# A change to a kernel

A Trainium2 kernel in Tile. Each change is traced through the code before it is run; then its result is given, and at the end why.

## The inputs

From the reference program:

~~~python
kernel_name = 'mk_gps_d4_gnn_r8_0fbc34'
~~~

The reference program's inputs, by name, type and shape:

~~~text
x: float32 [1250, 512]
src: int32 [20000]
dst: int32 [20000]
L0_gnn_W: float32 [512, 512]
L0_gnn_b: float32 [512]
L0_mix_ln1_g: float32 [2, 512]
L0_mix_ln1_b: float32 [2, 512]
L0_mix_ln2_g: float32 [2, 512]
L0_mix_ln2_b: float32 [2, 512]
L0_mix_Wq: float32 [2, 512, 512]
L0_mix_bq: float32 [2, 512]
L0_mix_Wk: float32 [2, 512, 512]
L0_mix_bk: float32 [2, 512]
L0_mix_Wv: float32 [2, 512, 512]
L0_mix_bv: float32 [2, 512]
L0_mix_Wo: float32 [2, 512, 512]
L0_mix_bo: float32 [2, 512]
L0_mix_proj: float32 [2, 256, 64]
L0_mix_W1: float32 [2, 512, 2048]
L0_mix_b1: float32 [2, 2048]
L0_mix_W2: float32 [2, 2048, 512]
L0_mix_b2: float32 [2, 512]
L0_ffn_gate_w: float32 [8, 512]
L0_ffn_w1: float32 [8, 512, 128]
L0_ffn_b1: float32 [8, 128]
L0_ffn_w2: float32 [8, 128, 512]
L0_ffn_b2: float32 [8, 512]
L0_ffn_sw1: float32 [512, 512]
L0_ffn_sb1: float32 [512]
L0_ffn_sw2: float32 [512, 512]
L0_ffn_sb2: float32 [512]
L1_gnn_W_l: float32 [512, 512]
L1_gnn_b_l: float32 [512]
L1_gnn_W_r: float32 [512, 512]
L1_gnn_gamma: float32 [512]
L1_gnn_beta: float32 [512]
L1_mix_norm_w: float32 [1, 1, 512]
L1_mix_w_qkv: float32 [512, 1536]
L1_mix_mem_kv: float32 [2, 8, 64, 8]
L1_mix_w_out: float32 [512, 512]
L1_mix_b_out: float32 [512]
L1_mix_out_norm_w: float32 [1, 1, 512]
L1_ffn_gw1: float32 [512, 256]
L1_ffn_gb1: float32 [256]
L1_ffn_gw2: float32 [256, 8]
L1_ffn_gb2: float32 [8]
L1_ffn_we1: float32 [8, 512, 1024]
L1_ffn_be1: float32 [8, 1024]
L1_ffn_we2: float32 [8, 1024, 512]
L1_ffn_be2: float32 [8, 512]
L2_gnn_W1: float32 [512, 512]
L2_gnn_b1: float32 [512]
L2_gnn_W2: float32 [512, 512]
L2_gnn_b2: float32 [512]
L2_mix_Wqkv: float32 [1536, 512]
L2_mix_Wout: float32 [512, 512]
L2_mix_bout: float32 [512]
L2_ffn_gate_w: float32 [512, 8]
L2_ffn_w1: float32 [8, 512, 256]
L2_ffn_w2: float32 [8, 256, 256]
L2_ffn_w3: float32 [8, 256, 512]
L2_ffn_n1: float32 [8, 256]
L2_ffn_n2: float32 [8, 256]
L3_gnn_W: float32 [512, 512]
L3_gnn_b: float32 [512]
L3_mix_W_v: float32 [512, 512]
L3_mix_W_theta: float32 [512, 512]
L3_ffn_gate_w: float32 [8, 512]
L3_ffn_w1: float32 [8, 512, 256]
L3_ffn_b1: float32 [8, 256]
L3_ffn_w2: float32 [8, 256, 512]
L3_ffn_b2: float32 [8, 512]
~~~

## The kernel

This version passes the check below. Parts that the changes do not touch are left out, as marked.

~~~python
from contextlib import ExitStack
import concourse.bass as bass
import concourse.tile as tile
from concourse import mybir
from concourse._compat import with_exitstack
from concourse.masks import make_identity
F32 = mybir.dt.float32
F16 = mybir.dt.float16
BF16 = mybir.dt.bfloat16
I32 = mybir.dt.int32
AF = mybir.ActivationFunctionType
OP = mybir.AluOpType
AX = mybir.AxisListType
T = 1250
D = 512
P = 128
NT, TP = 10, 125
NC = D // P
CH = [(0, 500), (500, 500), (1000, 250)]
H, C = 8, 64
E = 8
NB = 256
NE = 20000
EC = NE // TP
# ... lines 25 to 44 left out
def gps_d4_kernel(ctx: ExitStack, tc: tile.TileContext, a: dict, out: bass.AP):
# ... lines 46 to 50 left out
    wpool = ctx.enter_context(tc.tile_pool(name="wpool", bufs=3))
    dram = ctx.enter_context(tc.tile_pool(name="dram", bufs=1, space=bass.MemoryType.DRAM))
    psum = ctx.enter_context(tc.tile_pool(name="psum", bufs=8, space=bass.MemoryType.PSUM))
    x = None
    AT = None
# ... lines 56 to 106 left out
    def copy(o, i):
        turn[0] += 1
        if turn[0] % 2:
            nc.vector.tensor_copy(o, i)
        else:
            nc.scalar.copy(o, i)
    def bank():
        return psum.tile([P, 512], F32, tag="ps", name="ps")
    def load_w(src, n=D, engine=None):
# ... lines 116 to 119 left out
    def row_bc(src, n=D):
        r = S.small.tile([P, D], F32, tag="row", name="row")
# ... lines 122 to 127 left out
    def tok(t):
        return slice(t * TP, (t + 1) * TP)
# ... lines 130 to 135 left out
    def transposed(src):
        ps = bank()
        for c in range(NC):
            nc.tensor.transpose(ps[:, tok(c)], src[:, fea(c)], ident[:TP, :TP])
        return ps[:, :NC * TP].rearrange("p (c t) -> p c t", t=TP)
    def ln_stats(src):
        st = S.small.tile([TP, NT, 6], F32, tag="st", name="st")
        mv = S.small.tile([TP, NT, 2], F32, tag="mv", name="mv")
        for t in range(NT):
            nc.vector.bn_stats(st[:, t, :], src[:, t, :])
# ... lines 146 to 148 left out
        nc.vector.reciprocal(rstd, rstd)
        return mv, rstd
    def ln_tile(o, src, mv, rstd, t):
        nc.vector.tensor_scalar(o, src[:, t, :], mv[:, t, 0:1], rstd[:, t:t + 1],
                                op0=OP.subtract, op1=OP.mult)
    def ln_one(o, src, t, between=lambda: None):
        st = S.small.tile([TP, 6], F32, tag="st1", name="st1", bufs=4)
        nc.vector.bn_stats(st, src[:, t, :])
# ... lines 157 to 160 left out
        nc.vector.reciprocal(mv[:, 2:3], mv[:, 2:3])
        nc.vector.tensor_scalar(o, src[:, t, :], mv[:, 0:1], mv[:, 2:3], op0=OP.subtract, op1=OP.mult)
        return mv
    def ln_both(pool):
        xn = nat(pool, "xn")
        xnT = trn(pool, "xnT")
        mv, rstd = ln_stats(x)
        for t in range(NT):
            ln_tile(xn[:, t, :], x, mv, rstd, t)
            copy(xnT[:, :, tok(t)], transposed(xn[:, t, :]))
        return xn, xnT
    def ln_T(pool, src=None, gb=None):
        src = x if src is None else src
        xT = trn(pool, "xnT")
        mv, rstd = ln_stats(src)
        for t in range(NT):
            z = S.small.tile([TP, D], F32, tag="z", name="z")
            ln_tile(z, src, mv, rstd, t)
            ps = transposed(z)
            if gb is None:
                copy(xT[:, :, tok(t)], ps)
# ... lines 182 to 184 left out
    def ln_rows(pool, rows, then):
        xT = trn(pool, "xnT")
        for t in range(NT):
# ... lines 188 to 192 left out
            nc.vector.reciprocal(mv[:, 2:3], mv[:, 2:3])
            z = pool.tile([TP, D], F32, tag="z", name="z", bufs=5)
            nc.vector.tensor_scalar(z, x[:, t, :], mv[:, 0:1], mv[:, 2:3], op0=OP.subtract, op1=OP.mult)
            move(nc.sync, rows[tok(t), :], z)
            nc.scalar.copy(xT[:, :, tok(t)], transposed(z))
            then(xT, t)
        return xT
    def add_row(dst, row, engine=None):
        for t in range(NT):
            (engine or nc.gpsimd).tensor_tensor(dst[:, t, :], dst[:, t, :], row[:TP, :], op=OP.add)
    def add_to(dst, ps):
        nc.vector.tensor_tensor(dst, ps, dst, op=OP.add)
# ... lines 205 to 208 left out
    def top2(sc):
        r = []
        for i in range(2):
# ... lines 212 to 216 left out
            first = S.small.tile([TP, NT], F32, tag="first", name="first")
            nc.vector.tensor_reduce(first, eq, AX.X, OP.max)
            oh = S.small.tile([TP, NT, E], F32, tag=f"oh{i}", name=f"oh{i}")
            nc.vector.tensor_tensor(oh, rev, bc(first, E), op=OP.is_equal)
            r += [m, oh]
            if i == 0:
                rest = S.small.tile([TP, NT, E], F32, tag="rest", name="rest")
                nc.vector.scalar_tensor_tensor(rest, oh, -3e38, sc, op0=OP.mult, op1=OP.add)
                sc = rest
        return r
    def softmax8(lg):
# ... lines 228 to 230 left out
        nc.vector.tensor_tensor(s, lg, bc(m, E), op=OP.subtract)
        nc.scalar.activation(s, s, AF.Exp)
        nc.vector.tensor_reduce(m, s, AX.X, OP.add)
        nc.vector.reciprocal(m, m)
        nc.vector.tensor_tensor(s, s, bc(m, E), op=OP.mult)
        return s
    def choice_weights(m1, m2, soft):
        w1 = S.small.tile([TP, NT], F32, tag="w1", name="w1")
        w2 = S.small.tile([TP, NT], F32, tag="w2", name="w2")
        if soft:
            nc.vector.tensor_tensor(w2, m2, m1, op=OP.subtract)
            nc.scalar.activation(w2, w2, AF.Exp)
            nc.vector.tensor_scalar(w1, w2, 1.0, None, op0=OP.add)
            nc.vector.reciprocal(w1, w1)
            nc.vector.tensor_tensor(w2, w2, w1, op=OP.mult)
        else:
# ... lines 247 to 249 left out
            nc.vector.reciprocal(s, s)
# ... lines 251 to 253 left out
    def place(tmp, n_, m1, oh1, m2, oh2, soft=True, aside=lambda n: None):
# ... lines 255 to 263 left out
        ps = bank()
# ... lines 265 to 269 left out
        aside(3)
# ... lines 271 to 286 left out
        v.tensor_tensor(q[:, 0, :], end[:, 1, :], n[:, 1, :], op=OP.subtract)
        v.tensor_scalar(q[:, 0, :], q[:, 0, :], 2.0 * SL, None, op0=OP.mult)
        v.tensor_scalar(q[:, 1, :], n[:, 1, :], 2.0 * SL, None, op0=OP.mult)
        v.tensor_tensor(q[:, 2, :], end[:, 0, :], n[:, 0, :], op=OP.subtract)
# ... lines 291 to 297 left out
        slot = sm("r_slot", [TP, NT, E])
        v.tensor_tensor(slot, rank[:, :NT, :], q_(0), op=OP.add)
        v.tensor_tensor(slot, slot, single, op=OP.add)
# ... lines 301 to 320 left out
        ps = bank()
# ... lines 322 to 343 left out
        def weights():
            rest = sm("r_rest", [TP, 2, NT])
            v.tensor_copy(rest[:, 0, :], w1)
            v.tensor_copy(rest[:, 1, :], w2)
            piece = sm("r_piece", [TP, 3, 2, NT], BF16)
            for k in range(3):
                v.tensor_copy(piece[:, k], rest)
                if k < 2:
                    v.tensor_tensor(rest, rest, piece[:, k], op=OP.subtract)
# ... lines 353 to 362 left out
    class Experts:
        def __init__(self, pool, rows, idx, exi, weights, rare, ahead=2, bufs=6):
# ... lines 365 to 385 left out
        def start(self):
            for _ in range(self.ahead):
                self.fetch()
        def each(self, first, last):
            for n in range(first, last):
# ... lines 391 to 400 left out
    def by_feature(pool, xg):
        xgT = pool.tile([P, NC, 2 * SL], F32, tag="xgT", name="xgT", bufs=2)
        for j, g in enumerate(xg):
# ... lines 404 to 408 left out
    def put(pool, ps, i, scale, bias=None):
        y = pool.tile([SL, D], F32, tag="y", name="y", bufs=3)
        if bias is None:
            nc.scalar.mul(y, ps, scale)
        else:
            nc.vector.tensor_tensor(y, ps, bias, op=OP.add)
            nc.scalar.mul(y, y, scale)
        nc.scalar.dma_start(yd[i * SL:(i + 1) * SL, :], y)
    yd = dram.tile([NTI * SL, D], F32, name="yd")
    slots = [const.tile([TP, 2 * NT], I32, name=f"slots{n}") for n in range(4)]
    def arrive(pool, n, t, k):
# ... lines 420 to 422 left out
        tc.keep_in_program_order(nc.vector.tensor_tensor(x[:, t, :], x[:, t, :], y, op=OP.add))
    def arrive_normed(n, place, use):
        with tc.tile_pool(name="came", bufs=1) as pool:
# ... lines 426 to 430 left out
    class Gate:
# ... lines 432 to 434 left out
        def tile(self, xT, t):
            at = t % 4
            if at == 0:
                self.ps = bank()
            mm(self.ps[:E, tok(at)], [(self.gw[:, c, :], xT[:, c, tok(t)]) for c in range(self.kc)])
            if at == 3 or t == NT - 1:
                o = (t - at) * TP
                nc.vector.tensor_copy(self.T[:, o:o + (at + 1) * TP], self.ps[:E, :(at + 1) * TP])
        def logits(self):
            ps = bank()
            for t in range(NT):
                nc.tensor.transpose(ps[:TP, t * E:(t + 1) * E], self.T[:, tok(t)], ident[:E, :E])
# ... lines 447 to 449 left out
    def load_gate(src):
        k = src.shape[0] // P
        g = S.small.tile([P, NC, E], F32, tag="gw", name="gw")
        nc.sync.dma_start(g[:, :k, :], src.rearrange("(c p) e -> p c e", p=P))
        return g
    def expert_row(pool, src, e):
        r = pool.tile([P, D], F32, tag="erow", name="erow", bufs=3)
        nc.sync.dma_start(r, src[bass.ds(e, 1), :].to_broadcast([P, D]))
# ... lines 458 to 475 left out
    inv_in = None
    heavy = const.tile([1, 1], I32, name="heavy")
    EG = 10
    NEG = EC // EG
    adj = dram.tile([T * T + P, 1], F32, name="adj")
    class Graph:
        def __init__(self, pool, first, x):
            self.pool = pool
            self.next = 0
            nc.vector.tensor_scalar(first, x[:, 7:, :].rearrange("p t d -> p (t d)")[:, :T], 3e38, 0.0,
                                    op0=OP.is_gt, op1=OP.is_lt)
            for t in range(NT):
                move(nc.gpsimd, adj[t * TP * T:(t + 1) * TP * T, :].rearrange("(p d) o -> p (d o)", d=T), first)
            nc.gpsimd.dma_start(adj[T * T:T * T + TP, :], first[:, 0:1])
            n = RARE * SL // 8
            for k in range(8):
                r = (NTI - RARE) * SL + k * n
                nc.gpsimd.dma_start(yd[r:r + n, :], first[:n, :D])
            self.count = pool.tile([TP, EC], F32, name="count")
            self.cell = pool.tile([TP, EC], I32, name="cell")
        def start(self, z):
            pool = self.pool
            with tc.tile_pool(name="edges", bufs=1) as ep:
                half = EC // 2
                ei = ep.tile([half, 2, 2, TP], I32, name="ei")
                for k, n in enumerate(("src", "dst")):
# ... lines 502 to 505 left out
                self.keys = dram.tile([EC, TP], F32, name="keys")
                nc.sync.dma_start(self.keys.rearrange("(p c) e -> p (c e)", c=2), kf.rearrange("p c e -> p (c e)"))
# ... lines 508 to 517 left out
            nc.vector.tensor_scalar(self.off, self.key, self.waste, None, op0=OP.subtract)
# ... lines 519 to 524 left out
        def add(self):
# ... lines 526 to 530 left out
            row = pool.tile([TP, EG, TP], F32, tag="keyrow", name="keyrow", bufs=2)
            at = slice(g * EG, (g + 1) * EG)
            k = self.keys[at, :]
            row_in = bass.AP(tensor=k.tensor, offset=k.offset, ap=[[0, TP], [1, EG * TP]])
            move(nc.sync, row.rearrange("p j e -> p (j e)"), row_in)
            n = self.count[:, at]
            for j in range(EG):
                same = pool.tile([TP, TP], F32, tag="same", name="same", bufs=2)
                nc.vector.scalar_tensor_tensor(same, row[:, j, :], self.key[:, g * EG + j:g * EG + j + 1], self.mask,
                                               op0=OP.is_equal, op1=OP.mult, accum_out=n[:, j:j + 1])
            m = pool.tile([TP, EG], F32, tag="first", name="first", bufs=2)
# ... lines 542 to 546 left out
        def fetch(self, pool):
            nonlocal AT, inv_in
            ap = ctx.enter_context(tc.tile_pool(name="adjacency", bufs=1, side="right"))
            AT = ap.tile([TP, NT, T], BF16, name="AT")
            inv_in = ap.tile([P, T], F32, name="inv_in")
            self.into = pool.tile([TP, T], F32, name="into")
            for t in range(NT):
                at = pool.tile([TP, T], F32, tag="at", name="at", bufs=2)
                move(nc.gpsimd, at, adj[t * TP * T:(t + 1) * TP * T, :].rearrange("(p d) o -> p (d o)", d=T))
                nc.vector.tensor_copy(AT[:, t, :], at)
# ... lines 557 to 561 left out
        def degrees(self):
# ... lines 563 to 565 left out
            nc.tensor.transpose(ps[:1, :TP], most, ident[:TP, :TP])
            one = S.small.tile([1, 1], F32, tag="one", name="one")
            nc.vector.tensor_reduce(one, ps[:1, :TP], AX.X, OP.max)
            nc.vector.tensor_scalar(heavy, one, 256.0, None, op0=OP.is_gt)
            ps = bank()
            for d in range(NT):
                mm(ps[:TP, d:d + 1], [(self.into[:, tok(d)], ones[:TP, 0:1])])
            nc.vector.tensor_copy(degI, ps[:TP, :NT])
            for c0, cn in CH:
# ... lines 575 to 592 stand in the diff
        return ps[:TP, :]
    def gather_T(f, c0, cn, rows):
        ps = bank()
        mm(ps[:, :cn], [(rows[:, s, k, fea(f)], AT[:, s, c0:c0 + cn]) for s in range(NT) for k in range(3)])
        return ps[:, :cn]
    def over(rows, by_node, use):
# ... lines 599 to 607 stand in the diff
                                          .rearrange("(p d) o -> p (d o)", d=T)[:, c0:c0 + cn])
                        lo = pool.tile([TP, 500], BF16, tag="lo", name="lo", bufs=2)
                        nc.vector.tensor_tensor(lo[:, :cn], at[:, :cn], AT[:, s, c0:c0 + cn], op=OP.subtract)
                        for k in range(3):
                            flags = dict(start=(s == 0 and k == 0), stop=(s == NT - 1 and k == 2))
                            if by_node:
                                for (_, o), b in zip(ds, ps):
                                    nc.tensor.matmul(b[:TP, :], lo[:, o:o + TP], rows[:, s, k, :], **flags)
                            else:
                                for f, b in enumerate(ps):
                                    nc.tensor.matmul(b[:, :cn], rows[:, s, k, fea(f)], lo[:, :cn], **flags)
                    if by_node:
                        for (d, _), b in zip(ds, ps):
                            use(d, b[:TP, :])
                    else:
                        for f, b in enumerate(ps):
                            use(f, c0, cn, b[:, :cn])
    soon = {}
    def gained(xT, t, ps, gb):
        g, b, k = gb
        for c in range(NC):
            if c % 2:
                nc.scalar.activation(xT[:, c, tok(t)], ps[:, c, :], AF.Identity, bias=col(b, k + c), scale=col(g, k + c))
            else:
                nc.vector.tensor_scalar(xT[:, c, tok(t)], ps[:, c, :], col(g, k + c), col(b, k + c),
                                        op0=OP.mult, op1=OP.add)
    def l0_front(pool, x0, xn, hs):
# ... lines 635 to 638 left out
        before = None
        for t in range(NT + 1):
            if t < NT:
                mv = ln_one(xn[:, t, :], x0, t)
# ... lines 643 to 645 left out
                nc.vector.reciprocal(r[:, 1:2], r[:, 1:2])
                z = S.small.tile([TP, D], F32, tag="z", name="z")
                nc.vector.tensor_scalar(z, xn[:, t, :], r[:, 1:2], None, op0=OP.mult)
                xnT = S.small.tile([P, NC, TP], F32, tag="xnTt", name="xnTt")
                nc.scalar.copy(xnT, transposed(xn[:, t, :]))
                gained(yT, t, transposed(z), ("L0_mix_ln1_g", "L0_mix_ln1_b", 0))
                nc.gpsimd.tensor_tensor(xn[:, t, :], xn[:, t, :], bo[:TP, :], op=OP.add)
            if before is not None:
                u, m = before
                ps = bank()
                mm(ps[:TP, :], [(m[:, c, :], w[:, c, :]) for c in range(NC)])
                nc.vector.tensor_tensor(hs[:, u, :], ps[:TP, :], b[:TP, :], op=OP.add)
            before = t, xnT
        return yT, z
# ... lines 660 to 676 stand in the diff
        if yT is None:
            yT = ln_T(pool, xm, ("L0_mix_ln1_g", "L0_mix_ln1_b", 4 * i))
            add_row(xm, row_bc(a["L0_mix_bo"][i]), nc.vector)
        pj = S.small.tile([P, NB], F32, tag="pj", name="pj", bufs=1)
        nc.sync.dma_start(pj[0:C, :], a["L0_mix_proj"][i])
        nc.sync.dma_start(pj[C:P, :], a["L0_mix_proj"][i])
        cx = pool.tile([P, H, 2, C + 1], F32, tag="cx", name="cx")
        def proj_T(w, c, c0, cn, o, b):
            ps = bank()
            mm(ps[:, :cn], [(w[:, k, fea(c)], yT[:, k, c0:c0 + cn]) for k in range(NC)])
            nc.vector.tensor_scalar(o, ps[:, :cn], col(b, 4 * i + c), NORM, op0=OP.add, op1=OP.mult)
        with tc.tile_pool(name=f"kv{i}", bufs=1) as kp:
            v = kp.tile([TP, NT, H, C + 1], F32, tag="v", name="v")
# ... lines 690 to 692 left out
            wk = load_w(a["L0_mix_Wk"][i])
            tiny = S.small.tile([P, P], F32, tag="tiny", name="tiny", bufs=1)
            nc.vector.memset(tiny, 1e-4 * RATIO)
            floor = kp.tile([P, H, C + 1], F32, tag="floor", name="floor")
            def values():
                for t in range(NT):
                    ps = bank()
                    mm(ps[:TP, :], [(yT[:, c, tok(t)], wv[:, c, :]) for c in range(NC)])
# ... lines 701 to 706 left out
            def keys(c):
                kT = kp.tile([P, T], F32, tag="kT", name="kT", bufs=2)
                for c0, cn in CH:
                    proj_T(wk, c, c0, cn, kT[:, c0:c0 + cn], "L0_mix_bk")
                half = S.small.tile([TP, NT, 2], F32, tag="half", name="half")
                ps = bank()
                for c0, cn in CH:
                    sq = kp.tile([P, 500], F32, tag="sq", name="sq", bufs=2)
                    nc.scalar.activation(sq[:, :cn], kT[:, c0:c0 + cn], AF.Square)
                    for t, o in tiles_of(c0, cn):
                        mm(ps[:TP, 2 * t:2 * t + 2], [(sq[:, o:o + TP], halves)])
                nc.vector.tensor_copy(half, ps[:TP, :2 * NT].rearrange("p (t h) -> p t h", h=2))
                return kT, half
            def dashes(kT, low, t0):
                ex = kp.tile([TP, 2, 2, NB], F32, tag="ex", name="ex", bufs=7)
                ps = [bank() for _ in range(2)]
                for u in range(2):
                    for j in range(2):
                        hp = slice(j * C, (j + 1) * C)
                        mm(ps[j][:TP, u * NB:(u + 1) * NB], [(kT[hp, tok(t0 + u)], pj[hp, :])])
# ... lines 727 to 733 left out
            def weighted(c, low, half):
# ... lines 735 to 748 left out
                for j in range(2):
                    nc.scalar.activation(f[:, j, :], f[:, j, :], AF.Exp, bias=ng[:, j:j + 1], scale=-1.0)
                    w = kp.tile([TP, NT, C + 1], F32, tag=f"vw{j}", name=f"vw{j}", bufs=2)
# ... lines 752 to 754 left out
            class Context:
                def __init__(self, c, vw, ex):
                    self.c, self.vw, self.ex = c, vw, ex
                    self.ps = [bank() for _ in range(2)]
# ... lines 759 to 764 left out
                def end(self):
                    for j in range(2):
                        ct = kp.tile([C + 1, NB], F32, tag="ct", name="ct", bufs=2)
                        nc.scalar.copy(ct, self.ps[j][:C + 1, :NB])
# ... lines 769 to 777 left out
            aside()
            kT, half = keys(0)
            for c in range(NC):
# ... lines 781 to 788 left out
                aside()
# ... lines 790 to 792 left out
                if c + 1 < NC:
                    kT, half = keys(c + 1)
# ... lines 795 to 798 left out
        with tc.tile_pool(name=f"q{i}", bufs=1) as qp:
            wq = load_w(a["L0_mix_Wq"][i])
            wo = load_w(a["L0_mix_Wo"][i])
# ... lines 802 to 823 left out
            def mixed(t, qf):
                qfT = qp.tile([P, H, 2, TP], F32, tag="qfT", name="qfT", bufs=2)
                for h in range(0, H, 2):
                    ps = bank()
                    for k in range(4):
                        nc.tensor.transpose(ps[:, tok(k)], qf[:, h + k // 2, (k % 2) * P:(k % 2 + 1) * P],
# ... lines 830 to 834 left out
                for g in range(2):
# ... lines 836 to 841 left out
                    nc.vector.reciprocal(rd[:, 4 * g:4 * g + 4], pv[:, :, C])
# ... lines 843 to 845 left out
                copy(oT, transposed(ov.rearrange("p h c -> p (h c)")))
                ps = bank()
                mm(ps[:TP, :], [(oT[:, c, :], wo[:, c, :]) for c in range(NC)])
                add_to(xm[:, t, :], ps[:TP, :])
            before = None
            for c0, cn in CH:
# ... lines 852 to 856 left out
                for t, o in tiles_of(c0, cn):
# ... lines 858 to 860 left out
                    aside()
                    before = t, qf
            mixed(*before)
    def l0_mlp(pool, i, xm):
        yT = ln_T(pool, xm, ("L0_mix_ln2_g", "L0_mix_ln2_b", 4 * i))
        add_row(xm, row_bc(a["L0_mix_b2"][i]), nc.vector)
        with tc.tile_pool(name=f"mlp{i}", bufs=1) as mp:
# ... lines 868 to 872 left out
    def layer0_mixers():
# ... lines 874 to 876 left out
        with tc.tile_pool(name="l0a", bufs=1) as pool:
            xn = nat(pool, "xn")
            hs = nat(pool, "hs")
            with tc.tile_pool(name="l0n", bufs=1) as lp:
# ... lines 881 to 884 left out
                yT, z = l0_front(pool, x0, xn, hs)
                graph.start(z)
            for i in range(2):
                if i == 0:
                    l0_attention(pool, i, xn, yT, graph.add)
                else:
                    l0_attention(pool, i, xn)
                if i == 0:
                    while graph.next < NEG:
                        graph.add()
                    l0_mlp(pool, i, xn)
                else:
                    gscope.close()
                    x = ctx.enter_context(tc.tile_pool(name="rows", bufs=1, side="right")).tile([TP, NT, D], F32, name="x")
                    with tc.tile_pool(name="fetch", bufs=1) as fp:
                        graph.fetch(fp)
                        load_x(nc.gpsimd, x)
                        l0_mlp(pool, i, xn)
                        graph.degrees()
            with tc.tile_pool(name="gnn", bufs=1) as gp:
                l0_gnn(gp, hs, xn)
# ... lines 906 to 915 left out
    def layer0_ffn():
        DF = 128
        rows = dram.tile([T, D], F32, name="rows0")
        with tc.tile_pool(name="l0o", bufs=1) as op:
            def weights(e, n):
                w1 = op.tile([P, NC, DF], F32, tag="w1", name="w1", bufs=4)
                nc.sync.dma_start(w1, a["L0_ffn_w1"][bass.ds(e, 1), :, :].rearrange("o (c p) f -> p (o c) f", p=P))
                b1 = op.tile([P, 1], F32, tag="b1", name="b1", bufs=4)
                nc.sync.dma_start(b1, a["cols"][:, bass.ds(e + COL["L0_ffn_b1"], 1)])
                w2 = op.tile([P, D], F32, tag="w2", name="w2", bufs=4)
                nc.sync.dma_start(w2, a["L0_ffn_w2"][bass.ds(e, 1), :, :].rearrange("o f h -> f (o h)"))
# ... lines 927 to 930 left out
            def shared():
                hs = {}
                def hidden(c0, cn):
                    hs[c0] = op.tile([P, NC, 500], F32, tag="shT", name="shT", bufs=2)
                    for f in range(NC):
                        ps = bank()
                        mm(ps[:, :cn], [(sw1[:, c, fea(f)], xT[:, c, c0:c0 + cn]) for c in range(NC)])
                        nc.scalar.activation(hs[c0][:, f, :cn], ps[:, :cn], AF.Relu, bias=col("L0_ffn_sb1", f))
                        yield
                def output(c0, cn):
                    for t, o in tiles_of(c0, cn):
                        ps = bank()
                        mm(ps[:TP, :], [(hs[c0][:, k, o:o + TP], sw2[:, k, :]) for k in range(NC)])
# ... lines 944 to 948 left out
            def pieces(n):
                for _ in range(n):
                    next(shared, None)
            shared = shared()
            with tc.tile_pool(name="l0b", bufs=1) as pool:
                gate = Gate(pool, load_gate(a["L0_ffn_gate_w"]))
                for t in range(NT + 1):
                    if t < NT:
                        z = pool.tile([TP, D], F32, tag="z", name="z", bufs=5)
                        ln_one(z, x, t)
                        move(nc.sync, rows[tok(t), :], z)
                        nc.scalar.copy(xT[:, :, tok(t)], transposed(z))
# ... lines 961 to 964 left out
                idx, exi, slot_weights = place(pool, 3, m1, oh1, m2, oh2, soft=False, aside=pieces)
# ... lines 966 to 970 left out
            with tc.tile_pool(name="l0e", bufs=1) as pool:
                def use(_, loads):
                    for tiles, (w1, b1, w2, b2), xg in loads:
# ... lines 974 to 980 left out
                        for j, t in enumerate(tiles):
# ... lines 982 to 989 left out
    class LinearAttention:
# ... lines 991 to 993 left out
        def q_start(self, pool, t, wq):
            ps = bank()
            mm(ps[:TP, :], [(self.xT[:, c, tok(t)], wq[:, c, :]) for c in range(NC)])
# ... lines 997 to 1000 left out
            nc.vector.tensor_tensor(q, pv, bc(m, C), op=OP.subtract)
# ... lines 1002 to 1006 left out
            nc.vector.reciprocal(m, m)
            nc.vector.tensor_tensor(q, q, bc(m, C), op=OP.mult)
            return q
        def q_end(self, pool, q):
            qT = pool.tile([P, NC, TP], F32, tag="qT", name="qT", bufs=3)
            nc.scalar.copy(qT, transposed(q.rearrange("p h c -> p (h c)")))
# ... lines 1013 to 1022 left out
        def v_tile(self, v, t, wv):
            ps = bank()
            mm(ps[:TP, :], [(self.xT[:, c, tok(t)], wv[:, c, :]) for c in range(NC)])
            if self.rs is None:
                nc.scalar.copy(v[:, t, :], ps[:TP, :])
            else:
                nc.scalar.mul(v[:, t, :], ps[:TP, :], self.rs[:, t:t + 1])
        def v_mem(self):
# ... lines 1031 to 1036 left out
            nc.scalar.copy(self.mv, ps[:NMEM, :])
        def k_start(self, kp, c, wk, row):
            nk = T if self.mem is None else T + NMEM
            kT = kp.tile([P, T + NMEM], F32, tag="kT", name="kT", bufs=2)
            for c0, cn in CH:
                ps = bank()
                mm(ps[:, :cn], [(wk[:, k, fea(c)], self.xT[:, k, c0:c0 + cn]) for k in range(NC)])
                if row is None:
                    nc.scalar.copy(kT[:, c0:c0 + cn], ps[:, :cn])
                else:
                    nc.vector.tensor_tensor(kT[:, c0:c0 + cn], ps[:, :cn], row[:, c0:c0 + cn], op=OP.mult)
# ... lines 1048 to 1052 left out
            nc.vector.reciprocal(m[:, 1:2], m[:, 1:2])
# ... lines 1054 to 1056 left out
        def k_end(self, kp, c, kT, m, v, wo):
            kn = kp.tile([TP, NT, P], F32, tag="kn", name="kn", bufs=1)
            for t0 in range(0, NT, 4):
                k = min(4, NT - t0)
                ps = bank()
                for j in range(k):
                    nc.tensor.transpose(ps[:TP, fea(j)], kT[:, tok(t0 + j)], ident)
                copy(kn[:, t0:t0 + k, :], ps[:TP, :k * P].rearrange("p (t d) -> p t d", d=P))
            pairs = [(v[:, t, fea(c)], kn[:, t, :]) for t in range(NT)]
            if self.mem is not None:
# ... lines 1067 to 1069 left out
                copy(km, ps[:NMEM, :P])
                pairs.append((self.mv[:, fea(c)], km))
            ps = bank()
            mm(ps[:, :P], pairs)
            cb = S.small.tile([P, P], F32, tag="cb", name="cb")
            nc.vector.memset(cb, 0.0)
            for j in range(2):
                b = slice(j * C, (j + 1) * C)
                nc.vector.tensor_copy(cb[b, b], ps[b, b])
# ... lines 1079 to 1092 stand in the diff
            xn = nat(pool, "n1")
            xnT = trn(pool, "xnT")
            wv, wk, wo = soon["L1"]
            rs = S.small.tile([TP, NT], F32, tag="rs", name="rs", bufs=1)
            att = LinearAttention(pool, xnT, 64.0 ** -0.5, rs, a["L1_mix_mem_kv"])
            v = nat(pool, "n2")
            def turn(t, _, mv):
                n = S.small.tile([TP, 1], F32, tag="norm", name="norm", bufs=3)
                nc.scalar.activation(n, mv[:, 1:2], AF.Sqrt, scale=float(D))
                nc.vector.tensor_scalar(n, n, mv[:, 2:3], 1e-12, op0=OP.mult, op1=OP.max)
                nc.vector.reciprocal(rs[:, t:t + 1], n)
                nc.scalar.copy(xnT[:, :, tok(t)], transposed(xn[:, t, :]))
                if t:
                    att.v_tile(v, t - 1, wv)
            arrive_normed(3, lambda _, t: xn[:, t, :], turn)
            att.v_tile(v, NT - 1, wv)
            for t in range(NT):
                tc.keep_in_program_order(nc.gpsimd.tensor_tensor(x[:, t, :], x[:, t, :], xn[:, t, :], op=OP.add))
            nc.sync.dma_start(scales.rearrange("(t p) o -> p (t o)", p=TP), rs)
# ... lines 1112 to 1123 stand in the diff
            for f in range(NC):
                for c0, cn in CH:
                    nc.vector.tensor_tensor(mT[:, f, c0:c0 + cn], gather_T(f, c0, cn, rows), inv_in[:, c0:c0 + cn], op=OP.mult)
            def more(f, c0, cn, ps):
                nc.vector.tensor_tensor(ps, ps, inv_in[:, c0:c0 + cn], op=OP.mult)
                add_to(mT[:, f, c0:c0 + cn], ps)
            over(rows, False, more)
            hT = pool.tile([P, NC, T], F32, tag="n1", name="hT")
            for f in range(NC):
# ... lines 1133 to 1144 left out
                nc.vector.reciprocal(g[:, 0:1], g[:, 0:1])
                nc.vector.tensor_tensor(g[:, 0:1], g[:, 0:1], col("L1_gnn_gamma", f), op=OP.mult)
                nc.vector.tensor_tensor(g[:, 1:2], mv[:, 0:1], g[:, 0:1], op=OP.mult)
                nc.vector.tensor_tensor(g[:, 1:2], col("L1_gnn_beta", f), g[:, 1:2], op=OP.subtract)
# ... lines 1149 to 1152 left out
            def turned_back(t):
                ps = bank()
                for c in range(NC):
                    nc.tensor.transpose(ps[:TP, fea(c)], hT[:, c, tok(t)], ident)
                add_to(x[:, t, :], ps[:TP, :])
            def use(t, rows):
# ... lines 1159 to 1165 left out
                nc.vector.reciprocal(n, n)
# ... lines 1167 to 1169 left out
            with tc.tile_pool(name="l1o", bufs=1) as op:
                att.out(op, wq, use)
    def layer1_ffn():
        KH = 8
        rows = dram.tile([T, D], F32, name="rows1")
        with tc.tile_pool(name="l1o", bufs=1) as op:
            c0 = COL["L1_ffn_be1"]
            late = []
            def weights(e, n):
                pools = [wpool] * 3 + [op] if n % 2 == 0 and n < experts.often else [late[0]] * 4
                w = [p.tile([P, NC, D], F32, tag="w", name="w", bufs={wpool: 3, op: 1}.get(p, 4)) for p in pools]
                for u in range(2):
                    nc.sync.dma_start(w[u], a["L1_ffn_we1"][bass.ds(e, 1), :, u * D:(u + 1) * D]
                                      .rearrange("o (c p) h -> p (o c) h", p=P))
                b1 = op.tile([P, KH], F32, tag="b1", name="b1", bufs=3)
                nc.sync.dma_start(b1, a["cols"][:, bass.ds(e * KH + c0, KH)])
                for u in range(2):
                    nc.sync.dma_start(w[2 + u], a["L1_ffn_we2"][bass.ds(e, 1), u * D:(u + 1) * D, :]
                                      .rearrange("o (k p) d -> p (o k) d", p=P))
                return w[0:2], b1, w[2:4], expert_row(op, a["L1_ffn_be2"], e)
            with tc.tile_pool(name="l1b", bufs=1) as pool:
# ... lines 1191 to 1194 left out
                def then(xT, t):
                    for q0, cn in CH:
# ... lines 1197 to 1202 left out
                        for t, _ in tiles_of(q0, cn):
# ... lines 1204 to 1212 left out
            with tc.tile_pool(name="l1e", bufs=1) as pool:
                late.append(pool)
                def use(_, loads):
                    for tiles, (w1, b1, w2, b2), xg in loads:
# ... lines 1217 to 1223 left out
                        for j, t in enumerate(tiles):
# ... lines 1225 to 1230 left out
    def layer2_mixers():
        with tc.tile_pool(name="l2x", bufs=1) as pool:
            xn = nat(pool, "n1")
            xnT = trn(pool, "xnT")
            wv, wk, wo = soon["L2"]
            att = LinearAttention(pool, xnT, 1.0)
            v = nat(pool, "n2")
            def turn(t, *_):
                nc.scalar.copy(xnT[:, :, tok(t)], transposed(xn[:, t, :]))
                if t:
                    att.v_tile(v, t - 1, wv)
            arrive_normed(0, lambda _, t: xn[:, t, :], turn)
            att.v_tile(v, NT - 1, wv)
            row = S.small.tile([P, D], F32, tag="bias", name="bias", bufs=1)
# ... lines 1245 to 1256 stand in the diff
                    nc.gpsimd.tensor_tensor(x[:, t, :], x[:, t, :], row[:TP, :], op=OP.add)
                att.out(op, wq, use)
            sT = pool.tile([P, NC, T], F32, tag="n2", name="sT")
            for f in range(NC):
                for c0, cn in CH:
                    nc.vector.tensor_tensor(sT[:, f, c0:c0 + cn], gather_T(f, c0, cn, rows), xnT[:, f, c0:c0 + cn], op=OP.add)
            over(rows, False, lambda f, c0, cn, ps: add_to(sT[:, f, c0:c0 + cn], ps))
            with tc.tile_pool(name="l2g", bufs=1) as gp:
                ffn_unit(gp, sT, w1, w2, AF.Relu, lambda f: col("L2_gnn_b1", f), plain_finish(x))
    def rsqrt(pool, v, tag):
# ... lines 1267 to 1271 left out
        for _ in range(3):
# ... lines 1273 to 1277 left out
    def layer2_ffn():
        DH = 256
        GT = 9
        rows = dram.tile([T, D], F32, name="rows2")
        with tc.tile_pool(name="l2o", bufs=1) as op:
            def cols_of(e, name, tag):
                n = op.tile([P, 2], F32, tag=tag, name=tag, bufs=4)
                nc.sync.dma_start(n, a["cols"][:, bass.ds(e * 2 + COL[name], 2)])
# ... lines 1286 to 1295 left out
            def weights1(e, n):
                w1 = half1().rearrange("p (c n) -> p c n", c=NC)
                nc.sync.dma_start(w1, a["L2_ffn_w1"][bass.ds(e, 1), :, :].rearrange("o (c p) h -> p (o c) h", p=P))
                return w1
            with tc.tile_pool(name="l2b", bufs=1) as pool:
# ... lines 1301 to 1307 left out
            with tc.tile_pool(name="l2e", bufs=1) as pool:
# ... lines 1309 to 1320 left out
                class Group:
# ... lines 1322 to 1327 left out
                    def first(self, source):
# ... lines 1329 to 1331 left out
                        for _ in self.loads:
# ... lines 1333 to 1345 left out
                    def second(self):
# ... lines 1347 to 1349 left out
                        for i, (o, tiles) in zip(self.loads, self.at):
# ... lines 1351 to 1353 left out
                            nc.sync.dma_start(w2, a["L2_ffn_w2"][bass.ds(e, 1), :, :].rearrange("o (c p) h -> p (o c) h", p=P))
# ... lines 1355 to 1368 left out
                    def third(self):
                        for i, (o, tiles) in zip(self.loads, self.at):
# ... lines 1371 to 1373 left out
                            nc.sync.dma_start(w3, a["L2_ffn_w3"][bass.ds(e, 1), :, :].rearrange("o (c p) h -> p (o c) h", p=P))
# ... lines 1375 to 1380 left out
                            for j, t in enumerate(tiles):
# ... lines 1382 to 1384 left out
                def use(loads, source):
                    n = -(-len(loads) // 3)
                    g = [Group([experts.loads[k][0] for k in loads[i * n:(i + 1) * n]]) for i in range(3)]
                    g[0].first(source)
                    g[1].first(source)
                    g[0].second()
                    g[2].first(source)
# ... lines 1392 to 1397 left out
    def layer3_mixers():
        with tc.tile_pool(name="l3a", bufs=1) as pool:
            xnT, hs = trn(pool, "xnT"), nat(pool, "hs")
            dis = inv_sqrt_deg(degI)
            rows = pool.tile([TP, NT, 3, D], BF16, name="hs3")
            sums = [bank() for _ in range(NC)]
            w = []
            def product(t):
                ps = bank()
                mm(ps[:TP, :], [(xnT[:, c, tok(t)], w[0][:, c, :]) for c in range(NC)])
                nc.scalar.mul(hs[:, t, :], ps[:TP, :], dis[:, t:t + 1])
                thirds(pool, hs[:, t, :], rows[:, t])
            def turn(t, xn, _):
                if t == 0:
                    w.append(load_w(a["L3_gnn_W"], engine=nc.gpsimd))
                nc.scalar.copy(xnT[:, :, tok(t)], transposed(xn))
                for c in range(NC):
                    nc.tensor.matmul(sums[c][:, c * P:], xn[:, fea(c)], xn[:, c * P:],
# ... lines 1416 to 1418 left out
            arrive_normed(1, lambda pool, _: pool.tile([TP, D], F32, tag="xn", name="xn", bufs=3), turn)
# ... lines 1420 to 1424 left out
            for c in range(NC):
                copy(gram[:, c, c * P:], sums[c][:, c * P:])
            for c in range(1, NC):
# ... lines 1428 to 1430 left out
                copy(gram[:, c, :c * P], ps[:, :c * P])
            over(rows, True, lambda d, ps: add_to(hs[:, d, :], ps))
            def graph(t):
                ps = gather(t, rows)
                u = S.small.tile([TP, D], F32, tag="u", name="u")
                nc.vector.tensor_tensor(u, ps, hs[:, t, :], op=OP.add)
                nc.vector.scalar_tensor_tensor(u, u, dis[:, t:t + 1], b[:TP, :], op0=OP.mult, op1=OP.add)
# ... lines 1438 to 1442 left out
            for c in range(NC):
                ps = bank()
                mm(ps, [(gram[:, k, fea(c)], wv[:, k, :]) for k in range(NC)])
                copy(half[:, c, :], ps)
# ... lines 1447 to 1452 left out
            mean = S.small.tile([P, D], F32, tag="row", name="row")
            nc.scalar.copy(mean[:TP, :], ps[:TP, :])
            add_row(x, mean)
            graph(1)
            for c in range(NC):
                ps = bank()
                mm(ps, [(wt[:, k, fea(c)], half[:, k, :]) for k in range(NC)])
                nc.scalar.mul(kv[:, c, :], ps, 1.0 / (T * D ** 0.5))
            for t in range(NT):
# ... lines 1462 to 1464 left out
                mm(ps[:TP, :], [(xnT[:, c, tok(t)], kv[:, c, :]) for c in range(NC)])
                add_to(x[:, t, :], ps[:TP, :])
    def layer3_ffn():
        DF = 256
        rows = dram.tile([T, D], F32, name="rows3")
        with tc.tile_pool(name="l3o", bufs=1) as op:
            def weights(e, n):
# ... lines 1472 to 1475 left out
                nc.sync.dma_start(w1, a["L3_ffn_w1"][bass.ds(e, 1), :, :].rearrange("o (c p) f -> p (o c) f", p=P))
                nc.sync.dma_start(b1, a["cols"][:, bass.ds(e * 2 + COL["L3_ffn_b1"], 2)])
                nc.sync.dma_start(w2, a["L3_ffn_w2"][bass.ds(e, 1), :, :].rearrange("o (k p) d -> p (o k) d", p=P))
                return w1, b1, w2, expert_row(op, a["L3_ffn_b2"], e)
            with tc.tile_pool(name="l3b", bufs=1) as pool:
# ... lines 1481 to 1487 left out
            with tc.tile_pool(name="l3e", bufs=1) as pool:
                def use(_, loads):
                    for tiles, (w1, b1, w2, b2), xg in loads:
# ... lines 1491 to 1497 left out
                        for j, t in enumerate(tiles):
# ... lines 1499 to 1502 left out
            with tc.tile_pool(name="take", bufs=1) as pool:
                for t in range(NT):
                    for k in range(2):
                        arrive(pool, 2, t, k)
                    move(nc.sync, out[tok(t), :], x[:, t, :])
    for stage in (layer0_mixers, layer0_ffn, layer1_mixers, layer1_ffn,
                  layer2_mixers, layer2_ffn, layer3_mixers, layer3_ffn):
        with tc.tile_pool(name="small", bufs=2) as S.small:
# ... lines 1511 to 1513 left out
def _layout(inputs):
    import numpy as np
    given = {k: np.asarray(v) for k, v in inputs.items()}
    packed = {n for n, _ in COLS}
    arrays = {k: np.ascontiguousarray(v.T if k in _TURNED else v) for k, v in given.items() if k not in packed}
    arrays["L0_mix_proj"] = np.ascontiguousarray(given["L0_mix_proj"].transpose(0, 2, 1))
    arrays["cols"] = np.ascontiguousarray(
        np.concatenate([given[n].reshape(-1, P) for n, _ in COLS], axis=0).T)
# ... lines 1522 to 1538 left out
~~~

## The check

Each version is built for the chip and then run in the instruction-level simulator with its race detector on. The run must end, and the outputs must be finite and agree with the reference within bounds. A version can fail by a data race, a semaphore race, a deadlock, NaN or inf, wrong values, a read of memory that it has not written, or a refusal by the build. The simulator fills memory that was never written with NaN and refuses most reads of bytes that still belong to an earlier tile. Tile gives a tile its slot at its first write; tiles of one tag take their slots in the order in which the code first writes them, while other ready work may be reordered; a deadlock over slots is found when the kernel is built.

## Change 1, to the kernel above

~~~diff
--- before.py
+++ after.py
@@ -575,18 +575,18 @@
                 ps = bank()
                 mm(ps[:, :cn], [(ones[:TP, :], self.into[:, c0:c0 + cn])])
                 nc.vector.tensor_scalar(inv_in[:, c0:c0 + cn], ps[:, :cn], 1.0, None, op0=OP.max)
-            nc.vector.reciprocal(inv_in, inv_in)
     def inv_sqrt_deg(deg):
         r = S.small.tile([TP, NT], F32, tag="dis", name="dis")
         nc.scalar.activation(r, deg, AF.Sqrt, bias=ones[:TP, 0:1])
         nc.vector.reciprocal(r, r)
         return r
-    def thirds(pool, src, o):
-        nc.scalar.copy(o[:, 0, :], src)
-        rest = pool.tile([TP, D], F32, tag="rest3", name="rest3")
-        nc.vector.tensor_tensor(rest, src, o[:, 0, :], op=OP.subtract)
-        nc.scalar.copy(o[:, 1, :], rest)
-        nc.vector.tensor_tensor(o[:, 2, :], rest, o[:, 1, :], op=OP.subtract)
+    def thirds(pool, src, o, bufs=1):
+        order = tc.keep_in_program_order
+        order(nc.scalar.copy(o[:, 0, :], src))
+        rest = pool.tile([TP, D], F32, tag="rest3", name="rest3", bufs=bufs)
+        order(nc.vector.tensor_tensor(rest, src, o[:, 0, :], op=OP.subtract))
+        order(nc.scalar.copy(o[:, 1, :], rest))
+        order(nc.vector.tensor_tensor(o[:, 2, :], rest, o[:, 1, :], op=OP.subtract))
     def gather(d, rows):
         ps = bank()
         mm(ps[:TP, :], [(AT[:, s, tok(d)], rows[:, s, k, :]) for s in range(NT) for k in range(3)])
@@ -599,9 +599,9 @@
         some = nc.values_load(heavy[0:1, 0:1], min_val=0, max_val=1)
         with tc.If(some > 0):
             with tc.tile_pool(name="over", bufs=1) as pool:
+                ps = [bank() for _ in range(4)]
                 for c0, cn in CH:
                     ds = tiles_of(c0, cn)
-                    ps = [bank() for _ in range(len(ds) if by_node else NC)]
                     for s in range(NT):
                         at = pool.tile([TP, 500], F32, tag="at", name="at", bufs=2)
                         nc.sync.dma_start(at[:, :cn], adj[s * TP * T:(s + 1) * TP * T, :]
@@ -660,17 +660,24 @@
     def l0_gnn(pool, hs, xn):
         dis = inv_sqrt_deg(degO)
         rows = pool.tile([TP, NT, 3, D], BF16, name="hs3")
-        for t in range(NT):
-            nc.scalar.mul(hs[:, t, :], hs[:, t, :], dis[:, t:t + 1])
-            thirds(pool, hs[:, t, :], rows[:, t])
+        first = [bank() for _ in range(4)]
+        for s in range(NT):
+            nc.scalar.mul(hs[:, s, :], hs[:, s, :], dis[:, s:s + 1])
+            thirds(pool, hs[:, s, :], rows[:, s], 3)
+            for d, ps in enumerate(first):
+                for k in range(3):
+                    nc.tensor.matmul(ps[:TP, :], AT[:, s, tok(d)], rows[:, s, k, :],
+                                     start=(s == 0 and k == 0), stop=(s == NT - 1 and k == 2))
         over(rows, True, lambda d, ps: add_to(hs[:, d, :], ps))
         for t in range(NT):
-            ps = gather(t, rows)
+            ps = first[t][:TP, :] if t < 4 else gather(t, rows)
             u = S.small.tile([TP, D], F32, tag="u", name="u")
             nc.vector.tensor_tensor(u, ps, hs[:, t, :], op=OP.add)
             nc.scalar.activation(u, u, AF.Relu, scale=dis[:, t:t + 1])
             nc.vector.tensor_tensor(x[:, t, :], x[:, t, :], u, op=OP.add)
             nc.gpsimd.tensor_tensor(x[:, t, :], x[:, t, :], xn[:, t, :], op=OP.add)
+            if t == 5:
+                tc.keep_in_program_order(nc.vector.reciprocal(inv_in, inv_in))
     NORM = 64.0 ** -0.25
     RATIO = 256.0 ** -0.5
     def l0_attention(pool, i, xm, yT=None, aside=lambda: None):
@@ -1079,14 +1086,17 @@
             ps = bank()
             mm(ps, [(cb, wo[:, c, :])])
             nc.scalar.mul(self.mix[:, c, :], ps, m[:, 1:2])
-        def keys(self, kp, wk, row, v, wo):
+        def keys(self, kp, wk, row, v, wo, aside):
             last = None
             for c in range(NC):
                 k = self.k_start(kp, c, wk, row)
+                aside()
                 if c:
                     self.k_end(kp, c - 1, *last, v, wo)
+                    aside()
                 last = k
             self.k_end(kp, NC - 1, *last, v, wo)
+            aside()
     def layer1_mixers():
         scales = dram.tile([T, 1], F32, name="scales")
         with tc.tile_pool(name="l1x", bufs=1) as pool:
@@ -1112,12 +1122,14 @@
             wr = load_w(a["L1_gnn_W_r"])
             att.v_mem()
             rows = pool.tile([TP, NT, 3, D], BF16, name="n3")
-            for t in range(NT):
-                thirds(pool, xn[:, t, :], rows[:, t])
+            left = iter(range(NT))
+            def aside():
+                for _, t in zip(range(2), left):
+                    thirds(pool, xn[:, t, :], rows[:, t])
             with tc.tile_pool(name="l1k", bufs=1) as kp:
                 row = kp.tile([P, T], F32, name="row")
                 nc.sync.dma_start(row, bass.AP(tensor=scales.tensor, offset=scales.offset, ap=[[0, P], [1, T]]))
-                att.keys(kp, wk, row, v, wo)
+                att.keys(kp, wk, row, v, wo, aside)
             wl = load_w(a["L1_gnn_W_l"])
             wq = normed_w(0, norm_gain())
             mT = pool.tile([P, NC, T], F32, tag="n2", name="mT")
@@ -1245,12 +1257,14 @@
             r1, r2 = row_bc(a["L2_mix_bout"]), row_bc(a["L2_gnn_b2"])
             nc.gpsimd.tensor_tensor(row, r1, r2, op=OP.add)
             rows = pool.tile([TP, NT, 3, D], BF16, name="n3")
-            for t in range(NT):
-                thirds(pool, xn[:, t, :], rows[:, t])
+            left = iter(range(NT))
+            def aside():
+                for _, t in zip(range(2), left):
+                    thirds(pool, xn[:, t, :], rows[:, t])
             wq = load_w(a["L2_mix_Wqkv"][:, :D])
             w1, w2 = load_w(a["L2_gnn_W1"]), load_w(a["L2_gnn_W2"])
             with tc.tile_pool(name="l2k", bufs=1) as kp:
-                att.keys(kp, wk, None, v, wo)
+                att.keys(kp, wk, None, v, wo, aside)
             with tc.tile_pool(name="l2o", bufs=1) as op:
                 def use(t, rows):
                     add_to(x[:, t, :], rows)
~~~

### Trace

1. Hunks in diff order.
 - `degrees`: the trailing `nc.vector.reciprocal(inv_in, inv_in)` is removed.
 - `thirds`: gains `bufs=1`; its four instructions are wrapped in `tc.keep_in_program_order`; tag `rest3` takes `bufs`.
 - `over`: `ps` becomes four banks made once inside the If, shared by the three chunks.
 - `l0_gnn`: four banks `first` accumulate during the `thirds` loop, with `rest3` at 3 buffers; tiles 0..3 read them; the `inv_in` reciprocal sits at `t == 5`.
 - `LinearAttention.keys`: new argument `aside`, called between steps.
 - `layer1_mixers` and `layer2_mixers`: the `thirds` loop becomes an `aside` drawing from an iterator.

2. `inv_in` without the reciprocal in `degrees`. Who reads it before the new place? The printed readers are the `mT` loop and `more`, both in `layer1_mixers`. `l0_gnn` uses `degO` through `inv_sqrt_deg`, and its `over` lambda is `add_to(hs[:, d, :], ps)`. The maximum is written over chunks 0..499, 500..999 and 1000..1249 on all 128 partitions, since `ones[:TP, :]` gives 128 output rows. `l0_gnn` is called once after `graph.degrees()`, and its loop always reaches t = 5. One reciprocal over a fully written tile therefore precedes layer 1. The name is only read in `l0_gnn`, so the closure sees the value set by `fetch`. Closed.

3. `thirds`. Order: scalar copy to `o[:,0]`, vector subtract into `rest`, scalar copy to `o[:,1]`, vector subtract into `o[:,2]`. Operands and dtypes are unchanged. Can the program-order edges form a cycle with slots? With `rest3` at one buffer, tile t+1 is first written by the first vector subtract of call t+1, which needs all accessors of tile t; the last is the final subtract of call t, which comes earlier in code. Edges that point forward in code agree with that release. With three buffers the wait is on call t-3, also earlier. No backward edge arises. The helper is already applied to a vector and a gpsimd `tensor_tensor`; here it is handed scalar copies and a reciprocal, which are likewise single engine instructions. Its definition is not printed.

4. Do the kept edges cross the If of `over`? In `l0_gnn`, `thirds` comes before the If and the reciprocal after. The printed code already keeps instructions in `layer1_mixers` (gpsimd adds before `over`) and in `arrive` in later layers, after that If. The edge direction is still forward, so no wait on a later instruction appears.

5. `over`, by node. `tiles_of` covers 4, 4 and 2 tiles of 125. `zip(ds, ps)` stops at the shorter list, so chunk 2 uses banks 0 and 1. By feature: `enumerate(ps)` needs NC = 512/128 = 4, and four are given. Is a bank's old sum carried to the next chunk? `start=(s == 0 and k == 0)` opens each chunk; the Trainium skill's PSUM page says such a matmul clears the bits of its bank and overwrites. In chunk 2 by feature only columns 0..249 are written, and `b[:, :cn]` reads only those.

6. Can the chunk 1 matmul overwrite a bank while vector still reads chunk 0? Both are accesses to one tile, so the read-then-write dependency is tracked and a wait is generated. `more` writes `ps` in place in float32 and then adds it, which chains before the next start. Banks 2 and 3 in the last chunk are simply not touched. Closed.

7. PSUM slots in `l0_gnn`. The pool has tag `ps` with 8 slots, one bank each (512 × 4 = 2048 B). `first` takes 4 at s = 0, after the banks of `l0_mlp` and `degrees`, all earlier in code with finite reads. `over` takes 4 inside the If while `first` is still held: 4 + 4 = 8, exactly full. Had `over` still taken fresh banks per chunk, its second set would depend on release inside the If; with one set it does not. Between the `first` allocation and the If, does anything else ask for a bank? The loop has `scalar.mul`, `thirds` and matmuls only. Nothing does. After the If, t = 0..3 read `first[t]` without a new bank; t = 4 calls `gather`, by which time over's four banks are releasable. No deadlock.

8. The interleaved accumulation. At s = 0, d = 0..3, k = 0 has start; s = 5 has no flag; s = 9, k = 2 stops. Each d has its own bank, so the skill's warning about two open groups in one bank and quadrant does not apply. `AT[:, s, tok(d)]` is 125×125 BF16 and `rows[:, s, k, :]` is 125×512, giving 125×512, the same operands and order as `gather`. `rows[:, s]` is written by `thirds` of the same trip, before the matmul. `AT` is complete from `fetch`.

9. Do `hs` updates stay right? `hs[:, s]` is scaled, split, then `over` adds to it after all ten splits. Then `u = ps + hs`: one PSUM tensor and one SBUF tensor, legal for vector. Tiles 0..3 include both parts, as before.

10. Space. `rest3` grows by 2 × 2048 = 4096 B in the `gnn` pool. Constants, `small` and `load_w` are partly unprinted, so no total can be formed; the fetch and mlp pools are closed by then.

11. `keys`. Calls to `aside`: c = 0 once, c = 1, 2, 3 twice each, one at the end: 8 calls. Does zip lose an item? `zip(range(2), left)` asks the range first, so on the third step the range ends before `left` is advanced. Calls 1 to 5 give (0,1), (2,3), (4,5), (6,7), (8,9); the remaining three give nothing. All ten rows are written before `gather_T` and `over`.

12. Lifetimes there. `rest3` comes from the outer `l1x` or `l2x` pool while `l1k` or `l2k` is open; `rest3` and `rows` were already live beside that inner pool. `op.tile` under an inner pool in `layer0_ffn` is the same nesting. `xn` (tag n1) is only read by `thirds`; `hT` takes n1 afterwards. `v` (n2) yields to `mT` and `sT` after `keys`. `aside` takes no bank and `keys` carries only kT and m across it. In layer 1, all inputs of `thirds` precede `att.keys`.

13. Both printed callers of `keys` pass the new argument. In layer 3, `product` uses `thirds` with the default one buffer while `sums` holds four banks; `thirds` uses no PSUM, and its kept order follows the kept `arrive` adds in code order. `sums` is copied to `gram` before `over` takes four.

14. Weighing: no wrong index, missing write or backward wait was found. The riskiest new access is the pair of four-bank sets held together across the If, closed by `ps = [bank() for _ in range(4)]` against `bufs=8`. What remains uncertain is the unprinted space total and the builder's handling of the ordering edges. A pass is the forecast.

Verdict before the run: it passes the check (chance of passing: 82 in 100).

### Result

The version passed the check. It also gave the right result on a Trainium2 chip.

## Why change 1 passed

A near version deadlocked:

~~~text
DeadlockException: Deadlock detected!
Tile w_8934 (needed by I-8935, InstDMACopy from kernel.py::118) is waiting for a slot of tag 'w' (without tag= or offset=, a tile's tag is its name) of pool 'wpool' (bufs=3); all of that tag's slots are held by w_7598, w_7600, w_8928.
Tile ps_6877 (needed by I-6873, BassTileConditionalBlock from kernel.py::600) is waiting for a slot of tag 'ps' (without tag= or offset=, a tile's tag is its name) of pool 'psum' (bufs=8); only 3 of that tag's slots are held (by ps_6706, ps_6707, ps_6708), but this control-flow block can't start until as many are free as its body uses.
[cut]
~~~

From that version to this one (the hunks that bear on the fault; 6 others are left out):

~~~diff
--- before.py
+++ after.py
@@ -600,7 +600,7 @@
         with tc.If(some > 0):
             with tc.tile_pool(name="over", bufs=1) as pool:
+                ps = [bank() for _ in range(4)]
                 for c0, cn in CH:
                     ds = tiles_of(c0, cn)
-                    ps = [bank() for _ in range(len(ds) if by_node else NC)]
                     for s in range(NT):
                         at = pool.tile([TP, 500], F32, tag="at", name="at", bufs=2)
@@ -661,5 +661,5 @@
         dis = inv_sqrt_deg(degO)
         rows = pool.tile([TP, NT, 3, D], BF16, name="hs3")
-        first = [bank() for _ in range(3)]
+        first = [bank() for _ in range(4)]
         for s in range(NT):
             nc.scalar.mul(hs[:, s, :], hs[:, s, :], dis[:, s:s + 1])
@@ -671,5 +671,5 @@
         over(rows, True, lambda d, ps: add_to(hs[:, d, :], ps))
         for t in range(NT):
-            ps = first[t][:TP, :] if t < 3 else gather(t, rows)
+            ps = first[t][:TP, :] if t < 4 else gather(t, rows)
             u = S.small.tile([TP, D], F32, tag="u", name="u")
             nc.vector.tensor_tensor(u, ps, hs[:, t, :], op=OP.add)
~~~

The place most likely to break is `over`, which `l0_gnn` calls while its banks in `first` are still open: they are read only afterwards, in `ps = first[t][:TP, :] if t < 4 else gather(t, rows)`. The rule comes from the message: "this control-flow block can't start until as many are free as its body uses".

The near version ran `first = [bank() for _ in range(3)]` and, inside the If, took `bank() for _ in range(len(ds) if by_node else NC)` in every chunk: 4, then 4, then 2. The message names `ps_6706`, `ps_6707` and `ps_6708` as the only holders, very likely the three of `first`. That left 8 - 3 = 5 free, and the block still could not start, so its body was charged with more than 5. The exact charge is not printed; 8 is likely. The reads of `first` that would free it stand after the If and also read `hs`, which the If writes, so they could then never run. The `w` wait on `wpool` is likely a consequence.

Here `ps = [bank() for _ in range(4)]` stands before the chunk loop, so the body uses 4, and 4 held plus 4 used is exactly `bufs=8`. The start flag reopens each bank per chunk. Before the change nothing was held across the If, so up to 8 were free.

The trace in hindsight. The forecast was right, and step 7 decided it: four banks of `first` plus four of `over` fill eight.

One explanation there is false: "its second set would depend on release inside the If". The message puts the wait at the block's entry: with 3 held and 5 free, the block could not start at all. The count 4 + 4 = 8 stands. Step 6 is too wide in saying that banks 2 and 3 are not touched in the last chunk: that holds by node only, while by feature, the case of `more`, `enumerate(ps)` writes all four in every chunk. Its conclusion stands, since the tracked waits and the start flag cover them.

Recounted and holding: chunks of 4, 4 and 2 tiles; eight `aside` calls, of which five do work; 4096 B of added `rest3`.

The result settles the open doubts of steps 3, 4 and 10: the ordering helper on these instructions, its edges across the If, and the space total. Step 10 rested on left-out lines, and step 3 on a definition that is not printed.

To carry over. When PSUM tiles are held open across a Tile `If` whose body does not use them, add them to all the slots of that tag that the block's body uses, since the block waits at entry for that many to be free. Taking one set before the body's loop, not one per trip, lowers that demand.
